# A change to a kernel

A Trainium2 kernel in raw Bass. Each change is traced through the code before it is run; then its result is given, and at the end why.

## The inputs

From the reference program:

~~~python
kernel_name = 'mk_perceiver_d1_seqx_r4_40e0aa'
~~~

The reference program's inputs, by name, type and shape:

~~~text
x: float32 [64, 32, 512]
ctx_512: float32 [64, 257, 128]
L0_xattn_Wq: float32 [2048, 512]
L0_xattn_w_kc_q: float32 [16, 128, 384]
L0_xattn_w_kc_kv: float32 [16, 128, 128]
L0_xattn_W_qr: float32 [16, 384, 64]
L0_xattn_W_kr: float32 [16, 128, 64]
L0_xattn_Wo: float32 [512, 2048]
L0_attn_basis_q: float32 [64, 512]
L0_attn_phase_q: float32 [512, 64]
L0_attn_amp_q: float32 [512, 64]
L0_attn_basis_k: float32 [64, 512]
L0_attn_phase_k: float32 [512, 64]
L0_attn_amp_k: float32 [512, 64]
L0_attn_basis_v: float32 [64, 512]
L0_attn_phase_v: float32 [512, 64]
L0_attn_amp_v: float32 [512, 64]
L0_attn_basis_o: float32 [64, 512]
L0_attn_phase_o: float32 [512, 64]
L0_attn_amp_o: float32 [512, 64]
L0_ffn_amp_w: float32 [512, 512]
L0_ffn_amp_b: float32 [512]
L0_ffn_ph_w: float32 [512, 512]
L0_ffn_ph_b: float32 [512]
L0_ffn_ent_w: float32 [2, 512, 2048]
L0_ffn_ent_b: float32 [2, 2048]
L0_ffn_ent_pw: float32 [2, 2048, 512]
L0_ffn_ent_pb: float32 [2, 512]
L0_ffn_path_w: float32 [2, 2, 512, 512]
L0_ffn_path_b: float32 [2, 2, 512]
L0_ffn_phase: float32 [2, 2, 512]
L0_ffn_ln3_g: float32 [2, 512]
L0_ffn_ln3_b: float32 [2, 512]
L0_ffn_ln4_g: float32 [2, 512]
L0_ffn_ln4_b: float32 [2, 512]
~~~

## The kernel

This version passes the check below. Parts that the changes do not touch are left out, as marked.

~~~python
from contextlib import ExitStack
import numpy as np
import concourse.bass as bass
from concourse import mybir
ALU = mybir.AluOpType
ACT = mybir.ActivationFunctionType
F32 = mybir.dt.float32
F32R = mybir.dt.float32r
AX_X = mybir.AxisListType.X
P = 128
B, S, D = 64, 32, 512
L, DC = 257, 128
H, K = 16, 128
# ... lines 14 to 16 left out
TILES = B * S // P
BT = P // S
CD, CQ, CF = D // P, DQ // P, FE // P
SG = 8
NSG = S // SG
HG = 4
EPS = 1e-5
PI = float(np.pi)
W_Q, W_KCQ, W_QR, W_QR2, W_KR, W_KV, W_O, W_ALL = np.cumsum([0, D, DQ, CQ * R, CQ * R, P, P, D]).tolist()
def wait(engine, sem, value):
    if isinstance(value, int) and value <= 0:
        return
    engine.wait_ge(sem, value)
def repeat(engine, count, body):
    body(0)
    with engine.Fori(1, count) as i:
        body(i)
def repeat_to_last(engine, count, body):
    body(0)
    with engine.Fori(1, count - 1) as i:
        body(i)
    body(count - 1, final=True)
def multiply_parts(nc, out, left, right, start, stop):
    nc.tensor.matmul(out, left[0], right[0], start=start, stop=False)
    nc.tensor.matmul(out, left[0], right[1], start=False, stop=False)
# ... lines 42 to 58 stand in the diff
        used = []
        def sem(name):
# ... lines 61 to 74 stand in the diff
            return part[:, :, :, bass.ds(t * BT, BT)].rearrange("p c s b -> p c b s")
# ... lines 76 to 107 stand in the diff
                for u in range(4):
                    pe.wait_ge(normed, 4 * i + u + 1)
                    wait(pe, stored, 4 * i + u - 1)
                    for c in range(CD):
                        last = nc.tensor.transpose(flipped[:, u % 2, c * P:(c + 1) * P], xn[:, u, c * P:(c + 1) * P], ident[:])
                    last.then_inc(turned, 1)
# ... lines 114 to 131 stand in the diff
        sb = lambda n, s: ctx.enter_context(nc.sbuf_tensor(n, s, F32))
        used = []
        def sem(name):
            handle = ctx.enter_context(nc.semaphore(name))
            used.append(handle.num)
            return handle
        pair = lambda n, s: [ctx.enter_context(nc.sbuf_tensor(f"{n}_{part}", s, F32R)) for part in ("high", "low")]
        w = sb("b_w", [P, HG, W_ALL])
        w_parts = pair("b_w_parts", [P, 2, W_QR])
        table = sb("b_table", [P, 2, CQ, S])
        rot = sb("b_rot", [P, 2, CQ, SG, R])
        rot_parts = pair("b_rot_parts", [P, 2, CQ, SG, R])
        sin_part = sb("b_sin_part", [P, 2, CQ, SG, R])
        q_sb = sb("b_q", [P, 2, SG * B])
        m_sb = sb("b_m", [P, 2, SG * R])
        qr_sb = sb("b_qr", [R, 2, SG * B])
        w_vo = sb("b_w_vo", [P, 2, D])
        staged = sb("b_staged", [P, 2, B, HG // 2, S])
        ps = ctx.enter_context(nc.psum_tensor("b_ps", [P, 8, D], F32))
        w_loaded = [sem(f"b_w_loaded{u}") for u in range(HG)]
        staged_out = [sem(f"b_staged_out{u}") for u in range(2)]
        w_vo_out = [sem(f"b_w_vo_out{u}") for u in range(2)]
# ... lines 154 to 157 left out
        a_done, a_stored = sem("b_a_done"), sem("b_a_stored")
# ... lines 159 to 161 left out
        STEPS = HG * NSG
        TURNS = H // HG
        LAST = TURNS * STEPS
# ... lines 165 to 167 left out
        def a_count(i, hh, g):
            return (NSG + 1) * (HG * i + hh) + g + 1
        @block.sync
        def _(sp):
            def load(i, hh):
                wait(sp, qc_done, NSG * (HG * (i - 1) + hh + 1))
                sp.dma_start(w[:, hh], packed[bass.ds(HG * i + hh, 1)].rearrange("h p n -> p (h n)")).then_inc(w_loaded[hh], 16)
            def store(i, pair):
                sp.wait_ge(qc_stored, STEPS * i + (pair + 1) * STEPS // 2)
                sp.dma_start(q_out[:, :, bass.ds((2 * i + pair) * HG // 2 * S, HG // 2 * S)],
                             staged[:, pair].rearrange("p b h s -> p b (h s)")).then_inc(staged_out[pair], 16)
            def store_weights(i, hh):
                sp.wait_ge(a_stored, a_count(i, hh, NSG))
                sp.dma_start(w_vo_dram[:, bass.ds(HG * i + hh, 1)].rearrange("p h n -> p (h n)"), w_vo[:, hh % 2]).then_inc(w_vo_out[hh % 2], 16)
            sp.dma_start(table[:], rope_q).then_inc(table_loaded, 16)
            for hh in range(HG):
                load(0, hh)
            with sp.Fori(0, TURNS - 1) as i:
                for pair in range(2):
                    for hh in (2 * pair, 2 * pair + 1):
                        store_weights(i, hh)
                        load(i + 1, hh)
                    store(i, pair)
            for pair in range(2):
                for hh in (2 * pair, 2 * pair + 1):
                    store_weights(TURNS - 1, hh)
                store(TURNS - 1, pair)
            for pair in range(2):
                sp.wait_ge(staged_out[pair], 16 * TURNS)
                sp.wait_ge(w_vo_out[pair], 16 * 2 * TURNS)
        def rotated(engine, out, hh, g, column, which):
# ... lines 199 to 201 left out
            return engine.tensor_tensor(out, weight.to_broadcast(shape), angle.to_broadcast(shape), ALU.mult)
# ... lines 203 to 205 left out
            def body(i):
                for hh, g, m in turn_steps:
                    n = STEPS * i + m
                    if g == 0:
                        pool.wait_ge(w_loaded[hh], 16 * (i + 1))
                    wait(pool, rot_summed, n - 1)
                    rotated(nc.gpsimd, sin_part[:, m % 2], hh, g, W_QR2, 1).then_inc(sin_ready, 1)
            repeat(pool, TURNS, body)
        @block.vector
        def _(dve):
            def store_m(n, slot):
                dve.wait_ge(m_done, n + 1)
                wait(dve, qr_done, n - 1)
                nc.vector.tensor_copy(m_sb[:, slot], ps[:, 2 + slot]).then_inc(m_stored, 1)
# ... lines 220 to 228 left out
            def add_sin_part(n, m):
                dve.wait_ge(sin_ready, n + 1)
                dve.wait_ge(cos_ready, n + 1)
                nc.vector.tensor_tensor(rot[:, m % 2], rot[:, m % 2], sin_part[:, m % 2], ALU.add).then_inc(rot_summed, 1)
# ... lines 233 to 236 left out
            def body(i, final=False):
                first = isinstance(i, int) and i == 0
                for hh, g, m in turn_steps:
                    n = STEPS * i + m
                    more = not (final and m == STEPS - 1)
                    if more:
                        cos_part(i + (m + 1) // STEPS, n + 1, (m + 1) % STEPS)
                    if m or not first:
                        store_m(n - 1, (m - 1) % 2)
                    dve.wait_ge(rot_rounded, n + 1)
                    low_part(nc, rot_parts[1][:, m % 2], rot[:, m % 2], rot_parts[0][:, m % 2]).then_inc(rot_ready, 1)
                    if more:
                        add_sin_part(n + 1, (m + 1) % 2)
                    if g == 2 and not (final and hh == HG - 1):
                        split_weights(HG * i + hh + 1, (hh + 1) % HG)
# ... lines 252 to 254 left out
        def _(pe):
            def project_query(i, hh, g):
                if g == 0:
                    pe.wait_ge(w_split, HG * i + hh + 1)
                wait(pe, a_stored, a_count(i, hh, g) - 2)
# ... lines 260 to 271 left out
            def output_weight(i, hh):
                pe.wait_ge(a_stored, a_count(i, hh, NSG) - 2)
                nc.tensor.matmul(ps[:, (hh + NSG) % 2], w[:, hh, W_KV:W_KV + P], w[:, hh, W_O:W_O + D],
                                 start=True, stop=True).then_inc(a_done, 1)
            def reduce_query(n, m, i):
                hh, g = (m % STEPS) // NSG, m % NSG
                pe.wait_ge(m_stored, n + 1)
                pe.wait_ge(a_stored, a_count(i if m >= 0 else i - 1, hh, g))
# ... lines 280 to 290 left out
            def body(i):
                first = isinstance(i, int)
                for hh, g, m in turn_steps:
                    n = STEPS * i + m
                    project_query(i, hh, g)
                    product_m(n, m, hh)
                    if g == NSG - 1:
                        output_weight(i, hh)
                    if m >= 2 or not first:
                        carry_query(n - 2, m - 2)
                    if m >= 1 or not first:
                        reduce_query(n - 1, m - 1, i)
# ... lines 303 to 307 left out
        def _(act):
            def store_qr(n, m):
                act.wait_ge(qr_done, n + 1)
                wait(act, qc_done, n - 1)
                nc.scalar.activation(qr_sb[:, m % 2], ps[0:R, 4 + m % 2], ACT.Copy).then_inc(qr_stored, 1)
            def store_qc(n, m):
# ... lines 314 to 316 left out
                nc.scalar.activation(out, ps[:, 6 + m % 2].rearrange("p (s b) -> p s b", s=SG), ACT.Copy).then_inc(qc_stored, 1)
            def round_weights(i, head, hh):
                act.wait_ge(w_loaded[hh], 16 * (i + 1))
                wait(act, m_done, NSG * (head - 1))
                nc.scalar.activation(w_parts[0][:, hh % 2], w[:, hh, 0:W_QR], ACT.Copy).then_inc(w_rounded, 1)
            def round_rotated(n, m):
                act.wait_ge(rot_summed, n + 1)
                wait(act, m_done, n - 1)
                nc.scalar.activation(rot_parts[0][:, m % 2], rot[:, m % 2], ACT.Copy).then_inc(rot_rounded, 1)
            round_weights(0, 0, 0)
            round_rotated(0, 0)
            def body(i, final=False):
                first = isinstance(i, int) and i == 0
                for hh, g, m in turn_steps:
# ... lines 331 to 333 left out
                    nc.scalar.activation(q_sb[:, m % 2], ps[:, (hh + g) % 2], ACT.Copy).then_inc(a_stored, 1)
                    if g == NSG - 1:
# ... lines 336 to 338 left out
                        nc.scalar.activation(w_vo[:, hh % 2], ps[:, (hh + NSG) % 2], ACT.Copy).then_inc(a_stored, 1)
# ... lines 340 to 354 left out
def cross_attention(nc, cache_t, rope_kv, x, q_dram, w_vo_dram, x1, stat, ident, left_counted):
    with ExitStack() as ctx:
        sb = lambda n, s, dtype=F32: ctx.enter_context(nc.sbuf_tensor(n, s, dtype))
        pair = lambda n, s: [sb(f"{n}_{part}", s, F32R) for part in ("high", "low")]
        sem = lambda n: ctx.enter_context(nc.semaphore(n))
        CH = H // HG
        STEPS = BT * CH
# ... lines 362 to 370 left out
        total = sb("c_total", [P, 4])
# ... lines 372 to 378 left out
        scratch = sb("c_scratch", [P, D])
        row_sum, neg_mean, squares = (sb(f"c_{n}", [P, 1]) for n in ("row_sum", "neg_mean", "squares"))
# ... lines 381 to 385 left out
        table_loaded, x_loaded = sem("c_table_loaded"), sem("c_x_loaded")
# ... lines 387 to 389 left out
        scored, peaked, exped, normed = sem("c_scored"), sem("c_peaked"), sem("c_exped"), sem("c_normed")
        turned, et_stored, mix_done, mix_stored = sem("c_turned"), sem("c_et_stored"), sem("c_mix_done"), sem("c_mix_stored")
# ... lines 392 to 394 left out
        centred, squared, kept = sem("c_centred"), sem("c_squared"), sem("c_kept")
# ... lines 396 to 398 left out
        x_tiles = x.rearrange("(t p) d -> t p d", p=P)
# ... lines 400 to 402 left out
            def body(i):
                for u in range(BT):
                    b = BT * i + u
                    wait(sp, rotated_, b - BT + 1)
                    at = bass.ds(b, 1)
                    sp.dma_start(raw[:, u], cache_t[at].rearrange("b d l -> d (b l)")).then_inc(raw_loaded[u], 16)
                    half = DC // 2
                    for lo, hi in ((0, half), (half, 0)):
                        sp.dma_start(swapped[lo:lo + half, u], cache_t[at, hi:hi + half].rearrange("b d l -> d (b l)")).then_inc(raw_loaded[u], 16)
                    wait(sp, scored, CH * (b - BT + 1))
                    sp.dma_start(q[:, u], q_in[at].rearrange("b d x -> d (b x)")).then_inc(q_loaded[u], 16)
                sp.dma_start(x1[:, bass.ds(i, 1)].rearrange("p t d -> p (t d)"),
                             x_tiles[bass.ds(i, 1)].rearrange("t p d -> p (t d)")).then_inc(x_loaded, 16)
# ... lines 416 to 421 left out
            def body(i):
                for u in range(BT):
                    b = BT * i + u
                    pool.wait_ge(raw_loaded[u], 48 * (i + 1))
                    nc.gpsimd.tensor_tensor(part[:, 0], raw[:, u], table[:, 0], ALU.mult).then_inc(pool_chained, 1)
                    nc.gpsimd.tensor_tensor(part[:, 1], swapped[:, u], table[:, 1], ALU.mult).then_inc(pool_chained, 1)
                    pool.wait_ge(pool_chained, 2 * b + 2)
                    wait(pool, scored, CH * (b - BT + 1))
                    wait(pool, kv_turned, b - BT + 1)
                    nc.gpsimd.tensor_tensor(kv_t[:, u], part[:, 0], part[:, 1], ALU.add).then_inc(rotated_, 1)
                    pool.wait_ge(rotated_, b + 1)
            repeat(pool, TILES, body)
        @block.vector
        def _(dve):
# ... lines 436 to 440 left out
            def normalise(n, j):
                k = j % 4
                dve.wait_ge(exped, n + 1)
                nc.vector.reciprocal(inverse[:, k:k + 1], total[:, k:k + 1]).then_inc(dve_chained, 1)
                dve.wait_ge(dve_chained, n + 1)
                nc.vector.tensor_scalar(e[:, k], e[:, k], inverse[:, k:k + 1], None, ALU.mult).then_inc(normed, 1)
# ... lines 447 to 460 left out
            def body(i):
                first = isinstance(i, int)
                for j in range(STEPS):
                    n = STEPS * i + j
                    find_peak(n, j)
                    if j or not first:
                        normalise(n - 1, j - 1)
                    if j in stores:
                        back, u = stores[j]
                        if not (first and back):
                            store_mixed(i - back, u)
                    if j == 13 and not first:
                        add_out(i - 1)
                    if j == 15 and not first:
                        keep_moments(i - 1)
                    if first and j % CH == 3:
                        k = j // CH
                        dve.wait_ge(w_vo_rounded, k + 1)
                        low_part(nc, w_vo[1][:, 4 * k:4 * k + 4], w_vo_raw[:], w_vo[0][:, 4 * k:4 * k + 4]).then_inc(w_vo_split, 1)
# ... lines 480 to 489 left out
        def _(act):
            def exponential(n, j):
# ... lines 492 to 494 left out
                nc.scalar.activation(e[:, k], sc_ps[:, j % 2, 0:L], ACT.Exp, bias=peak[:, k:k + 1],
                                     accum_out=total[:, k:k + 1]).then_inc(exped, 1)
# ... lines 497 to 551 left out
        def _(pe):
            def score(n, b, t, j):
                u, c = j // CH, j % CH
                if c == 0:
                    pe.wait_ge(q_loaded[u], 16 * (t + 1))
                    pe.wait_ge(rotated_, b + 1)
                wait(pe, exped, n - 1)
                nc.tensor.matmul(sc_ps[:, j % 2, 0:L], q[:, u, c * P:(c + 1) * P], kv_t[:, u],
                                 start=True, stop=True).then_inc(scored, 1)
# ... lines 561 to 591 left out
            def body(i, first=False, final=False):
                for j in range(STEPS):
                    n, u = STEPS * i + j, j // CH
                    if not (final and j >= STEPS - 2):
                        ahead = (j + 2) % STEPS
                        t = i + (j + 2) // STEPS
                        score(n + 2, BT * t + ahead // CH, t, ahead)
                    if j % CH == 0:
                        turn_kv(BT * i + u, u)
                    if j in shares and not first:
                        project(i - 1, shares[j])
                    if j % CH == 2 and (j > CH or not first):
                        mix(BT * i + u - 1, (u - 1) % BT)
                    if j or not first:
                        turn_weights(n - 1, (j - 1) % STEPS)
# ... lines 607 to 615 left out
def root_deviations(nc, stat, eps, name):
    with nc.semaphore(f"{name}_rooted") as rooted, nc.semaphore(f"{name}_inverted") as inverted, nc.Block() as block:
        @block.scalar
        def _(act):
            nc.scalar.activation(stat[:, 1], stat[:, 1], ACT.Sqrt, bias=eps[:], scale=1.0 / D).then_inc(rooted, 1)
        @block.vector
        def _(dve):
            dve.wait_ge(rooted, 1)
            nc.vector.reciprocal(stat[:, 1], stat[:, 1]).then_inc(inverted, 1)
            dve.wait_ge(inverted, 1)
# ... lines 626 to 631 left out
def holo_weights(nc, amp_nat, phase_nat, basis_t, basis_o, amp_o, phase_o, half_pi, basis, score_w, value_w, out_w):
    with ExitStack() as ctx:
        sb = lambda n, s: ctx.enter_context(nc.sbuf_tensor(n, s, F32))
        sem = lambda n: ctx.enter_context(nc.semaphore(n))
# ... lines 636 to 640 left out
        ps = ctx.enter_context(nc.psum_tensor("h_ps", [P, 8, 512], F32))
# ... lines 642 to 656 left out
        def _(dve):
# ... lines 658 to 667 left out
            for n, step in enumerate(steps):
                step().then_inc(stepped, 1)
                dve.wait_ge(stepped, n + 1)
            dve.wait_ge(cosined, 2)
            nc.vector.tensor_tensor(amp[:], amp[:], phase[:], ALU.mult).then_inc(weighed, 1)
# ... lines 673 to 675 left out
            nc.vector.tensor_scalar(score_w[:].rearrange("p (t r) j -> p r t j", r=4),
                                    ps[0:HARM, 0:4, 0:4 * HARM].rearrange("p r (t j) -> p r t j", t=4),
                                    float(np.float32(1.0) / np.sqrt(np.float32(HD))), None, ALU.mult).then_inc(kept, 1)
            dve.wait_ge(kept, 1)
        @block.scalar
        def _(act):
# ... lines 682 to 684 left out
            nc.scalar.activation(phase[:], phase[:], ACT.Sin, bias=half_pi[:], scale=-1.0).then_inc(cosined, 1)
# ... lines 686 to 708 left out
def self_attention(nc, x1, stat, basis, score_w, value_w, out_w, ident, loads):
    with ExitStack() as ctx:
        sb = lambda n, s: ctx.enter_context(nc.sbuf_tensor(n, s, F32))
        sem = lambda n: ctx.enter_context(nc.semaphore(n))
        HH = 16
        xn = sb("d_xn", [P, 2, D])
# ... lines 715 to 717 left out
        u_sb = sb("d_u", [P, 2, BT, HG, S])
        shifted = sb("d_shifted", [P, 2, HH, S])
        e = sb("d_e", [P, 2, HH, S])
        peak, total, inverse = (sb(f"d_{n}", [P, 2, HH]) for n in ("peak", "total", "inverse"))
# ... lines 722 to 724 left out
        scratch = sb("d_scratch", [P, D])
        row_sum, neg_mean, squares = (sb(f"d_{n}", [P, 1]) for n in ("row_sum", "neg_mean", "squares"))
        ps = ctx.enter_context(nc.psum_tensor("d_ps", [P, 8, D], F32))
        T_BANK, R_BANK, U_BANK, S_BANK, P_BANK, Z_BANK = 0, 1, 2, 4, 5, 6
        fetched, normed, turned, turned_out = sem("d_fetched"), sem("d_normed"), sem("d_turned"), sem("d_turned_out")
        reduced_done, reduced_out = sem("d_reduced_done"), sem("d_reduced_out")
        u_done, u_out_a, u_out_d = sem("d_u_done"), sem("d_u_out_a"), sem("d_u_out_d")
        scored, peaked, shifted_out, exped, summed, inverted, weighed = (
            sem(f"d_{n}") for n in ("scored", "peaked", "shifted_out", "exped", "summed", "inverted", "weighed"))
        e_turned, e_out_a, e_out_d = sem("d_e_turned"), sem("d_e_out_a"), sem("d_e_out_d")
        z_done, z_out_a, z_out_d = sem("d_z_done"), sem("d_z_out_a"), sem("d_z_out_d")
        ro_done, ro_out, out_done, added = sem("d_ro_done"), sem("d_ro_out"), sem("d_out_done"), sem("d_added")
        centred, squared, kept, cleared = sem("d_centred"), sem("d_squared"), sem("d_kept"), sem("d_cleared")
        TURNS = TILES // 2
# ... lines 739 to 741 left out
        def copy_blocks(engine, batches):
            for b in batches:
                at = slice(b * S, (b + 1) * S)
                out, in_ = e_t[at, :, at], ps[at, P_BANK].rearrange("p (h s) -> p h s", h=HH)
                last = nc.vector.tensor_copy(out, in_) if engine == "dve" else nc.scalar.activation(out, in_, ACT.Copy)
            return last
# ... lines 748 to 751 left out
        def _(pool):
            nc.gpsimd.memset(e_t[:], 0.0).then_inc(cleared, 1)
            nc.gpsimd.memset(keys[:], 0.0).then_inc(cleared, 1)
            def body(i):
                for v in range(2):
                    t = 2 * i + v
                    wait(pool, turned, t - 1)
                    nc.gpsimd.tensor_tensor(xn[:, v], row_of(t), stat[:, 0, bass.ds(t, 1)].to_broadcast([P, D]), ALU.add).then_inc(fetched, 1)
                    pool.wait_ge(fetched, t + 1)
                    nc.gpsimd.tensor_tensor(xn[:, v], xn[:, v], stat[:, 1, bass.ds(t, 1)].to_broadcast([P, D]), ALU.mult).then_inc(normed, 1)
            repeat(pool, TURNS, body)
        @block.tensor
        def _(pe):
            def turn_input(t, v):
                pe.wait_ge(normed, t + 1)
                wait(pe, turned_out, t)
                for c in range(CD):
                    last = nc.tensor.transpose(ps[:, T_BANK, c * P:(c + 1) * P], xn[:, v, c * P:(c + 1) * P], ident[:])
                last.then_inc(turned, 1)
            def reduce_input(t, v):
# ... lines 772 to 774 left out
                for m in range(2):
                    for c in range(CD):
                        last = nc.tensor.matmul(ps[:, R_BANK, m * P:(m + 1) * P], basis[:, c, m * P:(m + 1) * P], xn_t[:, c],
                                                start=c == 0, stop=c == CD - 1)
                last.then_inc(reduced_done, 1)
            def score_weights(t, v):
                pe.wait_ge(reduced_out, t + 1)
                wait(pe, u_out_a, t)
                wait(pe, u_out_d, t)
                for g in range(2):
                    for k in range(HG):
                        h = 8 * g + 2 * k
                        last = nc.tensor.matmul(ps[:, U_BANK + g, k * P:(k + 1) * P], score_w[:, h:h + 2].rearrange("p h j -> p (h j)"),
                                                reduced[0:HARM, v], start=True, stop=True)
                last.then_inc(u_done, 1)
            def score(t, v):
                pe.wait_ge(u_out_a, t + 1)
                pe.wait_ge(u_out_d, t + 1)
                wait(pe, shifted_out, t)
                out = ps[:, S_BANK].rearrange("p (g q b s) -> p g b q s", g=2, q=2, b=BT)
                for g in range(2):
                    for b in range(BT):
                        last = nc.tensor.matmul(out[:, g, b], u_sb[:, g, b].rearrange("p k s -> p (k s)"),
                                                keys[:, v, b].rearrange("p q s -> p (q s)"), start=True, stop=True)
                last.then_inc(scored, 1)
            def value_weights(t, v):
                wait(pe, z_out_a, t)
                wait(pe, z_out_d, t)
                for g in range(2):
                    last = nc.tensor.matmul(ps[:, Z_BANK + g], reduced[HARM:2 * HARM, v],
                                            value_w[HARM:2 * HARM, 8 * g:8 * g + 8].rearrange("p h j -> p (h j)"), start=True, stop=True)
                last.then_inc(z_done, 1)
            def turn_weights(t, v):
                pe.wait_ge(weighed, t + 1)
                wait(pe, added, t)
                for c in range(HG):
                    last = nc.tensor.transpose(ps[:, P_BANK, c * P:(c + 1) * P],
                                               e[:, v, 4 * c:4 * c + 4].rearrange("p b s -> p (b s)"), ident[:])
                last.then_inc(e_turned, 1)
            def mix(t):
                for done in (e_out_a, e_out_d, z_out_a, z_out_d):
                    pe.wait_ge(done, t + 1)
                for h in range(HH):
                    last = nc.tensor.matmul(ps[0:HARM, R_BANK, 2 * P:3 * P], z_sb[:, h], e_t[:, h], start=h == 0, stop=h == HH - 1)
                last.then_inc(ro_done, 1)
            def project(t):
                pe.wait_ge(ro_out, t + 1)
                nc.tensor.matmul(ps[:, P_BANK], ro_sb[:], out_w[:], start=True, stop=True).then_inc(out_done, 1)
            def step(t, v, first=False, last=False):
                if not last:
                    turn_input(t, v)
                if not first:
# ... lines 827 to 841 stand in the diff
            with pe.Fori(1, TURNS) as i:
                step(2 * i, 0)
                step(2 * i + 1, 1)
            step(TILES, 0, last=True)
        @block.vector
        def _(dve):
            def shift(t, v):
                scores = ps[:, S_BANK].rearrange("p (h s) -> p h s", h=HH)
                dve.wait_ge(scored, t + 1)
                nc.vector.tensor_reduce(peak[:, v], scores, AX_X, ALU.max).then_inc(peaked, 1)
                dve.wait_ge(peaked, t + 1)
                nc.vector.tensor_tensor(shifted[:, v], scores, peak[:, v].unsqueeze(2).to_broadcast([P, HH, S]),
                                        ALU.subtract).then_inc(shifted_out, 1)
            def weigh(t, v):
                dve.wait_ge(exped, t + 1)
                nc.vector.tensor_reduce(total[:, v], e[:, v], AX_X, ALU.add).then_inc(summed, 1)
                dve.wait_ge(summed, t + 1)
                nc.vector.reciprocal(inverse[:, v], total[:, v]).then_inc(inverted, 1)
                dve.wait_ge(inverted, t + 1)
# ... lines 861 to 877 stand in the diff
                                                   accum_out=row_sum[:]).then_inc(added, 1)
                    dve.wait_ge(added, t)
                    nc.vector.tensor_scalar(neg_mean[:], row_sum[:], -1.0 / D, None, ALU.mult).then_inc(centred, 1)
                    dve.wait_ge(squared, t)
                    nc.vector.tensor_copy(stat[:, 0, bass.ds(t - 1, 1)], neg_mean[:])
                    nc.vector.tensor_copy(stat[:, 1, bass.ds(t - 1, 1)], squares[:]).then_inc(kept, 1)
            dve.wait_ge(cleared, 1)
            step(0, 0, first=True)
            step(1, 1)
            with dve.Fori(1, TURNS) as i:
                step(2 * i, 0)
                step(2 * i + 1, 1)
            step(TILES, 0, last=True)
        @block.scalar
        def _(act):
            def step(t, v, first=False, last=False):
                if not last:
                    act.wait_ge(turned, t + 1)
# ... lines 896 to 903 stand in the diff
                if not last:
                    act.wait_ge(reduced_done, t + 1)
                    wait(act, scored, t - 1)
                    wait(act, z_done, t - 1)
                    nc.scalar.activation(reduced[:, v], ps[:, R_BANK, 0:P], ACT.Copy)
                    for parity in range(2):
# ... lines 910 to 922 stand in the diff
                    nc.scalar.activation(ro_sb[:], ps[0:HARM, R_BANK, 2 * P:3 * P], ACT.Copy).then_inc(ro_out, 1)
                    act.wait_ge(centred, t)
                    wait(act, kept, t - 1)
                    nc.scalar.activation(scratch[:], row_of(t - 1), ACT.Square, bias=neg_mean[:], accum_out=squares[:]).then_inc(squared, 1)
            act.wait_ge(cleared, 2)
            step(0, 0, first=True)
            step(1, 1)
            with act.Fori(1, TURNS) as i:
                step(2 * i, 0)
                step(2 * i + 1, 1)
            step(TILES, 0, last=True)
LAYERS, PW, QUARTERS = 2, 2, 4
KQ = CF // QUARTERS
class FoldLoads:
    def __init__(self, nc, ctx, ent_in, ent_out, path, columns):
        sb = lambda n, s: ctx.enter_context(nc.sbuf_tensor(n, s, F32))
        sem = lambda n: ctx.enter_context(nc.semaphore(n))
        self.ent_in, self.ent_out, self.path, self.columns = ent_in, ent_out, path, columns
        self.left = sb("f_left", [P, CF // 2, D])
        self.right = sb("f_right", [P, CF // 2, D])
        self.paths = sb("f_paths", [P, PW, CD, D])
        self.col = sb("f_col", [P, 8 * CD + LAYERS * CF])
        self.quarter_loaded = [sem(f"f_quarter_loaded{q}") for q in range(2)]
        self.paths_loaded, self.col_loaded = sem("f_paths_loaded"), sem("f_col_loaded")
# ... lines 947 to 956 left out
def fold_weights(nc, loads, path, rows, half_pi, ident, folded, bias, out_norm):
    PB, PH = LAYERS, LAYERS + LAYERS * PW
    with ExitStack() as ctx:
        sb = lambda n, s: ctx.enter_context(nc.sbuf_tensor(n, s, F32))
        sem = lambda n: ctx.enter_context(nc.semaphore(n))
# ... lines 962 to 969 left out
        ps = ctx.enter_context(nc.psum_tensor("f_ps", [P, CD, D], F32))
        bias_ps = ctx.enter_context(nc.psum_tensor("f_bias_ps", [P, 2 * LAYERS, D], F32))
        rows_loaded, summed = sem("f_rows_loaded"), sem("f_summed")
        chained, cosined, multiplied, quarter_used, copied, pool_chained = (
            sem(f"f_{n}") for n in ("chained", "cosined", "multiplied", "quarter_used", "copied", "pool_chained"))
        accumulated, spread, modulated, gained, rounded, split = (
            sem(f"f_{n}") for n in ("accumulated", "spread", "modulated", "gained", "rounded", "split"))
# ... lines 977 to 981 left out
        def _(sp):
            sp.dma_start(row[:].rearrange("p r d -> p (r d)"), rows.rearrange("(o r) d -> o (r d)", o=1).to_broadcast([P, NR * D])).then_inc(rows_loaded, 16)
            for l in range(LAYERS):
                for q in range(QUARTERS):
                    turn = QUARTERS * l + q
                    if turn >= 2:
                        sp.wait_ge(quarter_used, turn - 1)
                        sp.wait_ge(accumulated, (turn - 1) * KQ)
# ... lines 990 to 996 left out
        def _(pool):
            nc.gpsimd.memset(ones[:], 1.0).then_inc(pool_chained, 1)
            pool.wait_ge(modulated, 1)
            for l in range(LAYERS):
                pool.wait_ge(paths_loaded, 16 * (l + 1))
                for p in range(PW):
                    mod = row[:, PH + l * PW + p].unsqueeze(1).to_broadcast([P, CD, D])
                    nc.gpsimd.tensor_tensor(paths[:, p], paths[:, p], mod, ALU.mult).then_inc(pool_chained, 1)
# ... lines 1005 to 1007 left out
                nc.gpsimd.tensor_tensor(raw[:, 1], paths[:, 0], paths[:, 1], ALU.add).then_inc(summed, 1)
# ... lines 1009 to 1030 left out
        def _(act):
            act.wait_ge(chained, 5)
            nc.scalar.activation(turns, row[:, MODS], ACT.Abs).then_inc(cosined, 1)
            act.wait_ge(cosined, 1)
            nc.scalar.activation(row[:, MODS], turns, ACT.Sin, bias=half_pi[:], scale=-1.0).then_inc(cosined, 1)
            act.wait_ge(cosined, 2)
            for n, j in enumerate(STAGES):
                if j % 2 == 0:
                    act.wait_ge(quarter_used, QUARTERS * (j // 2 + 1))
                    for m in range(CD):
                        nc.scalar.activation(raw[:, 0, m], ps[:, m], ACT.Copy).then_inc(copied, 1)
                for m in range(CD):
                    act.wait_ge(gained, CD * n + m + 1)
                    nc.scalar.activation(folded[0][:, j, m], raw[:, j % 2, m], ACT.Copy).then_inc(rounded, 1)
        @block.vector
        def _(dve):
            count = [0]
            def link(instruction):
                count[0] += 1
                instruction.then_inc(chained, 1)
                dve.wait_ge(chained, count[0])
            def sum_entangled(l):
                for k in range(CF):
# ... lines 1054 to 1058 left out
                    step = (nc.vector.tensor_scalar(sum_, right[:, slot], at, None, ALU.mult) if k == 0 else
                            nc.vector.scalar_tensor_tensor(sum_, right[:, slot], at, sum_, ALU.mult, ALU.add))
                    step.then_inc(accumulated, 1)
                    dve.wait_ge(accumulated, l * CF + k + 1)
            def finish(j, n):
# ... lines 1064 to 1069 left out
                for m in range(CD):
# ... lines 1071 to 1074 left out
                    nc.vector.tensor_scalar(matrix[:, m], matrix[:, m], col[:, GAIN + j * CD + m:GAIN + j * CD + m + 1], None, ALU.mult).then_inc(gained, 1)
                for m in range(CD):
                    dve.wait_ge(rounded, CD * n + m + 1)
# ... lines 1078 to 1098 left out
            nc.vector.tensor_scalar(phases, phases, float(np.sqrt(2.0)), None, ALU.mult).then_inc(modulated, 1)
# ... lines 1100 to 1111 left out
def feed_forward(nc, x2, stat, gate_w, gate_b, folded, bias, out_norm, eps, half_pi, ident, out):
    with ExitStack() as ctx:
        sb = lambda n, s, dtype=F32: ctx.enter_context(nc.sbuf_tensor(n, s, dtype))
        pair = lambda n, s: [sb(f"{n}_{part}", s, F32R) for part in ("high", "low")]
        sem = lambda n: ctx.enter_context(nc.semaphore(n))
        G, STEPS = 4, 4
        UNITS, TURNS = G * STEPS, TILES // G
# ... lines 1119 to 1123 left out
        xn = sb("e_xn", [P, G, D])
# ... lines 1125 to 1128 left out
        total, neg_mean, squares, deviation, rstd = (sb(f"e_{n}", [P, G]) for n in ("total", "neg_mean", "squares", "deviation", "rstd"))
        scratch = sb("e_scratch", [P, D])
# ... lines 1131 to 1133 left out
        fetched, normed, x_turned, x_turned_out = sem("e_fetched"), sem("e_normed"), sem("e_x_turned"), sem("e_x_turned_out")
        gated, angled, folded_angle, sined, sigmad, h_ready = (
            sem(f"e_{n}") for n in ("gated", "angled", "folded_angle", "sined", "sigmad", "h_ready"))
        multiplied, biased, centred, squared, rooted, inverted, y_normed, y_turned, y_out = (
            sem(f"e_{n}") for n in ("multiplied", "biased", "centred", "squared", "rooted", "inverted", "y_normed", "y_turned", "y_out"))
        weights_rounded, weights_split, x_split, h_rounded, h_split, y_split = (
            sem(f"e_{n}") for n in ("weights_rounded", "weights_split", "x_split", "h_rounded", "h_split", "y_split"))
        gained, summed, stored = sem("e_gained"), sem("e_summed"), sem("e_stored")
# ... lines 1142 to 1149 left out
        def _(sp):
# ... lines 1151 to 1153 left out
            def body(i):
                sp.wait_ge(summed, G * (i + 1))
                sp.dma_start(out_tiles[bass.ds(i, 1)].rearrange("i p u d -> p (i u) d"), y[:]).then_inc(stored, 16)
            repeat(sp, TURNS, body)
            sp.wait_ge(stored, 16 * TURNS)
        @block.gpsimd
        def _(pool):
            nc.gpsimd.memset(minus_quarter[:], -PI / 4).then_inc(preset, 1)
            def normalise_tiles(i):
                for u in range(G):
                    t = G * i + u
                    wait(pool, x_turned, t - G + 1)
                    nc.gpsimd.tensor_tensor(xn[:, u], row_of(t), stat[:, 0, bass.ds(t, 1)].to_broadcast([P, D]), ALU.add).then_inc(fetched, 1)
                    pool.wait_ge(fetched, t + 1)
                    nc.gpsimd.tensor_tensor(xn[:, u], xn[:, u], stat[:, 1, bass.ds(t, 1)].to_broadcast([P, D]), ALU.mult).then_inc(normed, 1)
            def body(i, final=False):
                if not final:
                    normalise_tiles(i + 1)
                for u in range(G):
                    t = G * i + u
                    done = 2 * t
                    pool.wait_ge(y_normed, UNITS * i + MM + u + 1)
                    nc.gpsimd.tensor_tensor(y[:, u], y[:, u], out_norm[:, 0], ALU.mult).then_inc(gained, 1)
                    pool.wait_ge(gained, done + 1)
                    nc.gpsimd.tensor_tensor(y[:, u], y[:, u], out_norm[:, 1], ALU.add).then_inc(gained, 1)
# ... lines 1179 to 1233 left out
            def body(i, final=False):
                pe.wait_ge(x_split, G * (i + 1))
                for r in range(2 * CD):
                    gate(i, r)
                for q in range(UNITS):
                    multiply(i, q)
                    if 2 <= q < MM + 2:
                        turn_y(i, q - 2)
                    if q in next_inputs and not final:
                        for u in next_inputs[q]:
                            turn_input(G * (i + 1) + u, u, i)
# ... lines 1245 to 1297 left out
        def _(dve):
# ... lines 1299 to 1309 left out
            def normalise(i, q):
                u, n = q % G, UNITS * i + q
                dve.wait_ge(rooted, n + 1)
                nc.vector.reciprocal(rstd[:, u:u + 1], deviation[:, u:u + 1]).then_inc(inverted, 1)
                dve.wait_ge(inverted, n + 1)
                nc.vector.tensor_scalar(y[:, u], y[:, u], neg_mean[:, u:u + 1], rstd[:, u:u + 1], ALU.add, ALU.mult).then_inc(y_normed, 1)
# ... lines 1316 to 1352 left out
def perceiver_block(nc, x, cache_t, packed, rope_q, rope_kv, amp_nat, phase_nat, basis_t, basis_o, amp_o, phase_o,
# ... lines 1354 to 1356 left out
    with ExitStack() as ctx:
        sb = lambda n, s: ctx.enter_context(nc.sbuf_tensor(n, s, F32))
        ident = sb("ident", [P, P])
        stat = sb("stat", [P, 2, TILES])
        eps = sb("eps", [P, 1])
        half_pi = sb("half_pi", [P, 1])
        ready = ctx.enter_context(nc.semaphore("ident_ready"))
        with nc.Block() as block:
            @block.gpsimd
            def _(pool):
# ... lines 1367 to 1370 left out
                nc.gpsimd.affine_select(out=ident[:], in_=ident[:], compare_op=ALU.not_equal, fill=1.0,
                                        base=0, pattern=[[-1, P]], channel_multiplier=1).then_inc(ready, 1)
                pool.wait_ge(ready, 4)
        with ExitStack() as scope:
            x_t = [scope.enter_context(nc.sbuf_tensor(f"x_t_{part}", [P, CD, S, B], F32R)) for part in ("high", "low")]
# ... lines 1376 to 1382 left out
        bias, out_norm = sb("bias", [P, 4, D]), sb("out_norm", [P, 2, D])
# ... lines 1384 to 1448 left out
~~~

## The check

Each version is built for the chip and then run in the instruction-level simulator with its race detector on. The run must end, and the outputs must be finite and agree with the reference within bounds. A version can fail by a data race, a semaphore race, a deadlock, NaN or inf, wrong values, a read of memory that it has not written, or a refusal by the build. The simulator fills memory that was never written with NaN and refuses most reads of bytes that still belong to an earlier tile.

## Change 1, to the kernel above

~~~diff
--- before.py
+++ after.py
@@ -42,17 +42,6 @@
     return nc.tensor.matmul(out, left[1], right[0], start=False, stop=stop)
 def low_part(nc, low, value, high):
     return nc.vector.tensor_tensor(low, value, high.bitcast(F32), ALU.subtract)
-class Chain:
-    def __init__(self, engine, sem, per_turn=0):
-        self.engine, self.sem, self.per_turn, self.base, self.n = engine, sem, per_turn, 0, 0
-    def turn(self, i):
-        if not isinstance(i, int) or i > 0:
-            assert self.n == self.per_turn, self.n
-        self.base, self.n = i * self.per_turn, 0
-    def __call__(self, instruction):
-        self.n += 1
-        instruction.then_inc(self.sem, 1)
-        self.engine.wait_ge(self.sem, self.base + self.n)
 def normalise_input(nc, x, x_t, ident, eps):
     with ExitStack() as ctx:
         sb = lambda n, s: ctx.enter_context(nc.sbuf_tensor(n, s, F32))
@@ -61,14 +50,15 @@
             handle = ctx.enter_context(nc.semaphore(name))
             used.append(handle.num)
             return handle
-        xin = sb("a_xin", [P, 4, D])
+        xin = sb("a_xin", [P, 2, 4, D])
         xn = sb("a_xn", [P, 4, D])
         total, neg_mean, squares, deviation, rstd = (
-            sb(f"a_{n}", [P, 4]) for n in ("total", "neg_mean", "squares", "deviation", "rstd"))
+            sb(f"a_{n}", [P, 2, 4]) for n in ("total", "neg_mean", "squares", "deviation", "rstd"))
         scratch = sb("a_scratch", [P, D])
         flipped = ctx.enter_context(nc.psum_tensor("a_flipped", [P, 2, D], F32))
         x_loaded = [sem(f"a_x_loaded{u}") for u in range(4)]
-        normed, turned, stored, chained = sem("a_normed"), sem("a_turned"), sem("a_stored"), sem("a_chained")
+        normed, turned, stored, chained, inverted = (
+            sem(f"a_{n}") for n in ("normed", "turned", "stored", "chained", "inverted"))
         centred, squared, rooted, rounded = sem("a_centred"), sem("a_squared"), sem("a_rooted"), sem("a_rounded")
         x_tiles = x.rearrange("(t p) d -> t p d", p=P)
         def placed(part, t):
@@ -76,32 +66,46 @@
         def by_batch(u):
             return flipped[:, u % 2].rearrange("p (c b s) -> p c b s", c=CD, b=BT)
         block = ctx.enter_context(nc.Block())
+        TURNS = TILES // 4
+        def in_pairs(engine, step):
+            step(0, 0)
+            step(1, 1)
+            with engine.Fori(1, TURNS // 2) as pair:
+                step(2 * pair, 0)
+                step(2 * pair + 1, 1)
+            step(TURNS, 0, last=True)
         @block.sync
         def _(sp):
-            def body(i):
+            def step(i, w, last=False):
+                if last:
+                    return
                 for u in range(4):
-                    wait(sp, normed, 4 * i + u - 3)
-                    sp.dma_start(xin[:, u], x_tiles[bass.ds(4 * i + u, 1)].rearrange("t p d -> p (t d)")).then_inc(x_loaded[u], 16)
-            repeat(sp, TILES // 4, body)
+                    wait(sp, normed, 4 * (i - 2) + u + 1)
+                    sp.dma_start(xin[:, w, u], x_tiles[bass.ds(4 * i + u, 1)].rearrange("t p d -> p (t d)")).then_inc(x_loaded[u], 16)
+            in_pairs(sp, step)
         @block.vector
         def _(dve):
-            chain = Chain(dve, chained, 5)
-            def body(i):
-                chain.turn(i)
+            def step(i, w, last=False):
+                if not last:
+                    for u in range(4):
+                        dve.wait_ge(x_loaded[u], 16 * (i + 1))
+                        nc.vector.tensor_reduce(total[:, w, u:u + 1], xin[:, w, u], AX_X, ALU.add).then_inc(chained, 1)
+                    dve.wait_ge(chained, 4 * (i + 1))
+                    nc.vector.tensor_scalar(neg_mean[:, w], total[:, w], -1.0 / D, None, ALU.mult).then_inc(centred, 1)
+                if not isinstance(i, int) or i > 0:
+                    normalise(i - 1, 1 - w)
+            def normalise(i, w):
+                dve.wait_ge(rooted, i + 1)
+                nc.vector.reciprocal(rstd[:, w], deviation[:, w]).then_inc(inverted, 1)
+                dve.wait_ge(inverted, i + 1)
                 for u in range(4):
-                    dve.wait_ge(x_loaded[u], 16 * (i + 1))
-                    chain(nc.vector.tensor_reduce(total[:, u:u + 1], xin[:, u], AX_X, ALU.add))
-                nc.vector.tensor_scalar(neg_mean[:], total[:], -1.0 / D, None, ALU.mult).then_inc(centred, 1)
-                dve.wait_ge(rooted, i + 1)
-                chain(nc.vector.reciprocal(rstd[:], deviation[:]))
-                for u in range(4):
-                    wait(dve, turned, 4 * i + u - 3)
-                    nc.vector.tensor_scalar(xn[:, u], xin[:, u], neg_mean[:, u:u + 1], rstd[:, u:u + 1], ALU.add,
+                    wait(dve, turned, 4 * (i - 1) + u + 1)
+                    nc.vector.tensor_scalar(xn[:, u], xin[:, w, u], neg_mean[:, w, u:u + 1], rstd[:, w, u:u + 1], ALU.add,
                                             ALU.mult).then_inc(normed, 1)
                 for u in range(4):
                     dve.wait_ge(rounded, 4 * i + u + 1)
                     low_part(nc, placed(x_t[1], 4 * i + u), by_batch(u), placed(x_t[0], 4 * i + u)).then_inc(stored, 1)
-            repeat(dve, TILES // 4, body)
+            in_pairs(dve, step)
         @block.tensor
         def _(pe):
             def body(i):
@@ -114,18 +118,20 @@
             repeat(pe, TILES // 4, body)
         @block.scalar
         def _(act):
-            def body(i):
-                act.wait_ge(centred, i + 1)
-                for u in range(4):
-                    wait(act, squared, 4 * i + u)
-                    nc.scalar.activation(scratch[:], xin[:, u], ACT.Square, bias=neg_mean[:, u:u + 1],
-                                         accum_out=squares[:, u:u + 1]).then_inc(squared, 1)
-                act.wait_ge(squared, 4 * i + 4)
-                nc.scalar.activation(deviation[:], squares[:], ACT.Sqrt, bias=eps[:], scale=1.0 / D).then_inc(rooted, 1)
-                for u in range(4):
-                    act.wait_ge(turned, 4 * i + u + 1)
-                    nc.scalar.activation(placed(x_t[0], 4 * i + u), by_batch(u), ACT.Copy).then_inc(rounded, 1)
-            repeat(act, TILES // 4, body)
+            def step(i, w, last=False):
+                if not last:
+                    act.wait_ge(centred, i + 1)
+                    for u in range(4):
+                        wait(act, squared, 4 * i + u)
+                        nc.scalar.activation(scratch[:], xin[:, w, u], ACT.Square, bias=neg_mean[:, w, u:u + 1],
+                                             accum_out=squares[:, w, u:u + 1]).then_inc(squared, 1)
+                    act.wait_ge(squared, 4 * i + 4)
+                    nc.scalar.activation(deviation[:, w], squares[:, w], ACT.Sqrt, bias=eps[:], scale=1.0 / D).then_inc(rooted, 1)
+                if not isinstance(i, int) or i > 0:
+                    for u in range(4):
+                        act.wait_ge(turned, 4 * (i - 1) + u + 1)
+                        nc.scalar.activation(placed(x_t[0], 4 * (i - 1) + u), by_batch(u), ACT.Copy).then_inc(rounded, 1)
+            in_pairs(act, step)
     return used
 def query_path(nc, packed, rope_q, x_t, w_vo_dram, q_dram):
     with ExitStack() as ctx:
@@ -827,15 +833,14 @@
                     value_weights(t - 1, 1 - v)
                 if not last:
                     reduce_input(t, v)
+                if not last:
+                    score_weights(t, v)
                 if not first:
                     turn_weights(t - 1, 1 - v)
                 if not last:
-                    score_weights(t, v)
+                    score(t, v)
                 if not first:
                     mix(t - 1)
-                if not last:
-                    score(t, v)
-                if not first:
                     project(t - 1)
             step(0, 0, first=True)
             step(1, 1)
@@ -861,17 +866,19 @@
                 nc.vector.tensor_tensor(e[:, v], e[:, v], inverse[:, v].unsqueeze(2).to_broadcast([P, HH, S]), ALU.mult).then_inc(weighed, 1)
             def step(t, v, first=False, last=False):
                 if not first:
-                    shift(t - 1, 1 - v)
                     dve.wait_ge(z_done, t)
                     wait(dve, ro_done, t - 1)
                     nc.vector.tensor_copy(z_sb[:, 0:8].rearrange("p h j -> p (h j)"), ps[:, Z_BANK]).then_inc(z_out_d, 1)
                     weigh(t - 1, 1 - v)
-                    dve.wait_ge(e_turned, t)
-                    copy_blocks("dve", (0, 1)).then_inc(e_out_d, 1)
                 if not last:
                     dve.wait_ge(u_done, t + 1)
                     wait(dve, scored, t)
                     nc.vector.tensor_copy(u_sb[:, 1], ps[:, U_BANK + 1].rearrange("p (k b s) -> p b k s", k=HG, b=BT)).then_inc(u_out_d, 1)
+                if not first:
+                    dve.wait_ge(e_turned, t)
+                    copy_blocks("dve", (0, 1)).then_inc(e_out_d, 1)
+                if not last:
+                    shift(t, v)
                 if not first:
                     dve.wait_ge(out_done, t)
                     nc.vector.scalar_tensor_tensor(row_of(t - 1), ps[:, P_BANK], 1.0, row_of(t - 1), ALU.mult, ALU.add,
@@ -896,8 +903,6 @@
                     wait(act, reduced_done, t)
                     nc.scalar.activation(xn_t[:], ps[:, T_BANK].rearrange("p (c x) -> p c x", c=CD), ACT.Copy).then_inc(turned_out, 1)
                 if not first:
-                    act.wait_ge(shifted_out, t)
-                    nc.scalar.activation(e[:, 1 - v], shifted[:, 1 - v], ACT.Exp).then_inc(exped, 1)
                     act.wait_ge(z_done, t)
                     wait(act, ro_done, t - 1)
                     nc.scalar.activation(z_sb[:, 8:16].rearrange("p h j -> p (h j)"), ps[:, Z_BANK + 1], ACT.Copy).then_inc(z_out_a, 1)
@@ -910,13 +915,16 @@
                         at = slice(parity * HARM, (parity + 1) * HARM)
                         last_key = nc.scalar.activation(keys[at, v, :, parity], ps[at, R_BANK, P:2 * P].rearrange("p (b s) -> p b s", b=BT), ACT.Copy)
                     last_key.then_inc(reduced_out, 1)
+                    act.wait_ge(u_done, t + 1)
+                    wait(act, scored, t)
+                    nc.scalar.activation(u_sb[:, 0], ps[:, U_BANK].rearrange("p (k b s) -> p b k s", k=HG, b=BT), ACT.Copy).then_inc(u_out_a, 1)
                 if not first:
                     act.wait_ge(e_turned, t)
                     copy_blocks("act", (2, 3)).then_inc(e_out_a, 1)
                 if not last:
-                    act.wait_ge(u_done, t + 1)
-                    wait(act, scored, t)
-                    nc.scalar.activation(u_sb[:, 0], ps[:, U_BANK].rearrange("p (k b s) -> p b k s", k=HG, b=BT), ACT.Copy).then_inc(u_out_a, 1)
+                    act.wait_ge(shifted_out, t + 1)
+                    wait(act, e_turned, t - 1)
+                    nc.scalar.activation(e[:, v], shifted[:, v], ACT.Exp).then_inc(exped, 1)
                 if not first:
                     act.wait_ge(ro_done, t)
                     wait(act, out_done, t - 1)
~~~

### Trace

1. Hunks in the diff's order.
   - `Chain` is deleted.
   - `normalise_input`: `xin` becomes [P, 2, 4, D], the statistics become [P, 2, 4], and `inverted` is added. The four `x_loaded[u]` stay.
   - `in_pairs` drives SP, DVE and ACT. The SP load throttle moves from `4 * i + u - 3` to `4 * (i - 2) + u + 1`. DVE normalises one turn late. ACT copies `flipped` one turn late.
   - `self_attention`, PE: `score_weights` and `score` move earlier.
   - `self_attention`, DVE: `shift` works on tile t, after the `u_sb` and `e_t` copies.
   - `self_attention`, ACT: the `u_sb` copy moves up, and the exponential works on tile t with a new wait on `e_turned`.

2. `Chain`. Its printed use is in `normalise_input`, where it is removed too. DVE's replacement waits are `chained` at 4(i+1) and `inverted` at i+1. Turn 0 gives four reduces and `chained` 4; turn 3 gives 16. Each count agrees.

3. Trip counts. TILES = 64·32/128 = 16 and TURNS = 4. `in_pairs` runs step(0,0), step(1,1), then pair = 1 gives step(2,0) and step(3,1), then step(4,0,last). The last step on DVE runs `normalise(3, 1)`, the slot turn 3 filled. SP returns on last. PE still runs four bodies.

4. Could phase a deadlock? DVE step 1 reduces turn 1, raises `centred` to 2, then `normalise(0, 0)` waits `rooted` 1, which ACT raised in step 0. ACT step 1 waits `centred` 2, squares turn 1, raises `rooted` 2, then waits `turned` 1..4. PE turns after `normed` 1..4, and DVE's `rounded` waits are met by ACT's copies. SP's step 2 waits `normed` 1..4, raised in DVE step 1. The last step drains turn 3. No cycle appears.

5. Are the two statistics slots reused safely? DVE writes `neg_mean[:, 0]` for turn 2 after normalise(0) and the `rounded` waits that depend on its `normed`. ACT's squares of turn 0 ended before `rooted` 1, on which DVE waited. ACT writes `deviation[:, 0]` for turn 2 after `centred` 3, which DVE issues after its own wait on `inverted` 1. `xn[:, u]` waits `turned` 4(i-1)+u+1, PE's read of the previous turn. PE's `stored` 4i+u-1 still guards `flipped[:, u % 2]`. These close.

6. Are the bytes of `xin` reloaded too early? The turn 2 load into slot 0, u = 0 waits `normed` 1. The reduce and the square of turn 0 precede `rooted` 1, which precedes that normalise. No old reader remains, so the data slots are sound.

7. The load semaphores are another matter. Before, the load for turn i, tile u waited `normed` 4(i-1)+u+1, so DVE had consumed the previous load on `x_loaded[u]`, through its own wait, before the next was issued. One load per semaphore was outstanding.
   Now, for i = 0 the SP wait value is u-7, from -7 to -4, and for i = 1 it is u-3, from -3 to 0. `wait` returns on each of these integers. SP therefore issues eight loads with no wait between them: turn 0 into slot 0 and turn 1 into slot 1, both `.then_inc(x_loaded[u], 16)`.

8. What does DVE wait for? `dve.wait_ge(x_loaded[u], 16 * (i + 1))` is 16 at turn 0. Could the sum reach 16 with turn 0 unfinished? The Trainium skill's page on DMA says that each engine in a transfer posts its own +1, that completion is not FIFO per issuing engine, and that with two transfers in flight on one semaphore a wait for 16·(k+1) can pass before transfer k has landed, because the later one fills the count. A [128, 512] load uses 16 engines. Suppose 15 increments come from turn 0 and one from turn 1 on a faster engine: 16 is met while one engine's eight partitions of `xin[:, 0, u]` are still in flight. The reduce then reads them.

9. Does anything else order them? Between the issue of turn 0's and turn 1's loads for the same u stand three other loads and no wait. DVE's only guard on `xin` is this count. The same holds in the steady state: turn 2's load for u waits `normed` u+1, raised in DVE step 1 after the turn 1 reduces had passed their wait at 32, so turns 1 and 2 are ordered. Turn 3's load waits `normed` 5+u, raised in DVE step 2 after the wait at 48. Hence only turns 0 and 1 overlap, but on each of the four semaphores.

10. Correction to step 9 on steady state: turn 2's issue depends on `normed`, not on the load semaphore, but DVE's program order carries the dependence, so that pair does close. The opening pair does not.

11. `self_attention`, possible deadlock. For step t PE runs score_weights(t), turn_weights(t-1), score(t), mix(t-1), project(t-1). DVE runs weigh(t-1), the `u_sb` copy, block copies, shift(t), add. ACT runs z, reduced and keys, `u_sb`, block copies, exp(t), ro. Each wait looks to something earlier: weigh(t-1) needs exp(t-1) of the previous step; score(t) needs both `u_sb` copies, which do not need score(t); mix needs the e copies, placed before shift and exp. Step 0 and the last step skip halves consistently.

12. `self_attention`, buffers. exp(t) overwrites `e[:, v]` after `e_turned` t-1, the turn of tile t-2. shift(t) overwrites `shifted[:, v]`, read by exp(t-2), after weigh(t-1) waited `exped` t. `S_BANK` is guarded by `shifted_out` t, and `P_BANK` by `added`. mix writes `R_BANK` after `e_out_a`, which ACT raises behind its `R_BANK` reads. `U_BANK` is guarded by the `u_out` pair. These close; the waits inside reduce_input are left out.

13. Weighing. Loops, slots and the attention reorder hold. The opening loads of turns 0 and 1 share each `x_loaded[u]` unordered, and the wait at 16 can be met by increments of either. This arises at the first DVE wait of phase a, before anything else. The forecast is a semaphore race; the doubt is whether the detector treats two loads of one queue as ordered.

Verdict before the run: it fails with a semaphore race (chance of passing: 17 in 100).

### Result

The version failed with a semaphore race.

~~~text
SemaphoreRace: DVE (I-109) waits for semaphore $101 a_x_loaded0 >= 16, which can be met by SP (I-75) (incremented it to 16) and also by SP (I-79) (incremented it to 32): on hardware the wait may pass after either.
~~~

## Trying a fix

Step 7 found this: on a_x_loaded0, SP's I-75 is turn 0's load and I-79 turn 1's, issued with no wait between. By step 8, DVE's I-109 needs 16 from I-75 alone. A semaphore per slot and tile separates them and keeps both slots prefetched; all four tiles need it.

~~~diff
--- before.py
+++ after.py
@@ -57,5 +57,5 @@
         scratch = sb("a_scratch", [P, D])
         flipped = ctx.enter_context(nc.psum_tensor("a_flipped", [P, 2, D], F32))
-        x_loaded = [sem(f"a_x_loaded{u}") for u in range(4)]
+        x_loaded = [[sem(f"a_x_loaded{w}_{u}") for u in range(4)] for w in range(2)]
         normed, turned, stored, chained, inverted = (
             sem(f"a_{n}") for n in ("normed", "turned", "stored", "chained", "inverted"))
@@ -82,5 +82,5 @@
                 for u in range(4):
                     wait(sp, normed, 4 * (i - 2) + u + 1)
-                    sp.dma_start(xin[:, w, u], x_tiles[bass.ds(4 * i + u, 1)].rearrange("t p d -> p (t d)")).then_inc(x_loaded[u], 16)
+                    sp.dma_start(xin[:, w, u], x_tiles[bass.ds(4 * i + u, 1)].rearrange("t p d -> p (t d)")).then_inc(x_loaded[w][u], 16)
             in_pairs(sp, step)
         @block.vector
@@ -89,5 +89,5 @@
                 if not last:
                     for u in range(4):
-                        dve.wait_ge(x_loaded[u], 16 * (i + 1))
+                        dve.wait_ge(x_loaded[w][u], 8 * (i - w) + 16)
                         nc.vector.tensor_reduce(total[:, w, u:u + 1], xin[:, w, u], AX_X, ALU.add).then_inc(chained, 1)
                     dve.wait_ge(chained, 4 * (i + 1))
~~~

Each slot's semaphore receives two loads. Its waits are 16, 16, 32, 32 for turns 0 to 3. The second load of a slot waits for `normed`, raised after DVE's wait for the first, so it cannot meet that wait early. Four more semaphores are needed, and the left-out handling of `used` is a small risk. The larger doubt is a later fault in `self_attention`, whose left-out waits the first stop may have hidden. Chance of passing: 84 in 100.

The patched version passed the check.

The pass confirms that separate semaphores remove the shared count, and that no later fault in `self_attention` was hidden from this check; the patched version was not run on a chip. The patch cures the fault: the first two turns' loads still overlap, and each wait can be met by its own slot's loads alone. It costs four more semaphores and takes back no part of the change. The printed lines show no other place to mend.

## Why change 1 failed

A transfer's engines each post +1 and completion is not FIFO per issuing engine, so a second transfer in flight can fill the first one's count; the Trainium skill's DMA page gives this rule.

The kernel before used `wait(sp, normed, 4 * i + u - 3)`, which at turn 1 is u+1, so DVE had already passed its wait on turn 0's load.

A run of the failing version on a chip can go wrong: the reduce may read stale partitions, as that page observed on trn2 (this kernel not run there).

The trace in hindsight. Steps 7 and 8 decided it. Step 9's ordering of turns 1 and 2 and of turns 2 and 3 also holds, so only the opening pair on each of the four semaphores is exposed. The doubt in step 13, whether the detector orders two loads of one queue, is settled for this pair: it does not order their increments on the one semaphore for DVE's wait. Step 12 left the waits inside `reduce_input` open, as those lines are left out; the patched version's pass shows no fault there under this check.

To carry over. When a load buffer is doubled and the producer's throttle moves back a turn, evaluate its first wait values: if they let two loads on one DMA semaphore be in flight, a wait for the first load's count no longer proves that load landed.
